# A change to a kernel

A Trainium2 kernel in raw Bass. Each change is traced through the code before it is run; then its result is given, and at the end why.

## The inputs

The reference program's inputs, by name, type and shape:

~~~text
x: float32 [8, 2048, 128]
adj: int32 [2048, 2048]
L0_gnn_W: float32 [128, 128]
L0_gnn_a: float32 [256, 1]
L0_gnn_node_weights: float32 [2048]
L0_gnn_node_bias: float32 [2048]
L0_gnn_ln_gamma: float32 [128]
L0_gnn_ln_beta: float32 [128]
L1_gnn_W_q: float32 [128, 128]
L1_gnn_W_k: float32 [128, 128]
L1_gnn_W_v: float32 [128, 128]
L1_gnn_W_o: float32 [128, 128]
L1_gnn_b_o: float32 [128]
L2_gnn_W_self: float32 [128, 128]
L2_gnn_b_self: float32 [128]
L2_gnn_W_neigh: float32 [128, 128]
L2_gnn_b_neigh: float32 [128]
L3_gnn_W: float32 [128, 128]
L3_gnn_a: float32 [256, 1]
~~~

## The kernel

This version passes the check below. Parts that the changes do not touch are left out, as marked.

~~~python
from contextlib import ExitStack
import concourse.bass as bass
from concourse import mybir
ALU = mybir.AluOpType
ACT = mybir.ActivationFunctionType
AX = mybir.AxisListType
F32 = mybir.dt.float32
F16 = mybir.dt.float16
BF16 = mybir.dt.bfloat16
I32 = mybir.dt.int32
P = 128
B = 8
N = 2048
F = 128
T = N // P
HEADS = 4
HD = F // HEADS
BANK = 512
CH = N // BANK
# ... lines 20 to 22 left out
SHIFT_UNIT = 1024.0
class Scope:
    used_sems = []
    def __init__(self, nc, stack, name):
        self.nc, self.stack, self.name = nc, stack, name
    def sb(self, name, shape, dtype=F32):
        return self.stack.enter_context(self.nc.sbuf_tensor(f"{self.name}_{name}", shape, dtype))
    def ps(self, name, shape, dtype=F32):
        return self.stack.enter_context(self.nc.psum_tensor(f"{self.name}_{name}", shape, dtype))
    def sem(self, name):
        sem = self.nc.alloc_semaphore(name=f"{self.name}_{name}")
        self.used_sems.append(sem)
        return sem
    def block(self):
        return self.stack.enter_context(self.nc.Block())
# ... lines 38 to 41 left out
def node_tiles(dram, b):
    return dram[bass.ds(b, 1)].rearrange("one (p t) f -> p (one t f)", p=P)
def flat(buf):
    return buf.rearrange("p t f -> p (t f)")
# ... lines 46 to 69 left out
        def take(n):
            self.used, a = self.used + n, self.used
            return words[:, a:a + n]
# ... lines 73 to 77 left out
        self.span, self.low, self.high = take(B), take(B), take(B)
# ... lines 79 to 93 left out
        nc.vector.tensor_scalar(self.ext_diag, keep["ident"][0:2 * B, 0:2 * B], self.ext_col, None, ALU.mult).then_inc(self.diag_done, 1)
# ... lines 95 to 107 left out
        low, high = self.low.unsqueeze(2).to_broadcast(by_batch), self.high.unsqueeze(2).to_broadcast(by_batch)
# ... lines 109 to 125 left out
        nc.tensor.transpose(self.ext_ps, self.ext, keep["ident"][:]).then_inc(self.ext_turned, 1)
# ... lines 127 to 129 left out
        nc.tensor.transpose(self.rows_ps, self.factor.rearrange("p b t -> p (b t)"), keep["ident"][:]).then_inc(self.rows_turned, 1)
# ... lines 131 to 133 left out
def masks_and_nodes0(nc, io, keep):
    E = F + 2
# ... lines 136 to 141 left out
        mbias = s.sb("mbias", [P, 2, N], BF16)
        x = [s.sb(f"x{k}", [P, T, F]) for k in range(2)]
        hn = [s.sb(f"hn{k}", [P, T, F]) for k in range(2)]
        hT = s.sb("hT", [P, N])
# ... lines 146 to 153 left out
        products = s.sb("products", [P, 2, F])
# ... lines 155 to 167 left out
        scale = s.sb("scale", [P, T, P])
# ... lines 169 to 175 left out
        tp_ps = s.ps("tp_ps", [P, 2, BANK])
        pj_ps = s.ps("pj_ps", [P, 2, BANK])
        weights_in, consts_ready, ident_ready = s.sem("weights_in"), s.sem("consts_ready"), s.sem("ident_ready")
        adj_loaded, x_loaded = [s.sem(f"adj_loaded{k}") for k in range(2)], [s.sem(f"x_loaded{k}") for k in range(2)]
# ... lines 180 to 187 left out
        x_normed, h_turned, hT_kept = s.sem("x_normed"), s.sem("h_turned"), s.sem("hT_kept")
# ... lines 189 to 201 left out
        def last(b):
            return isinstance(b, int) and b == B - 1
        def first(b):
            return isinstance(b, int) and b == 0
# ... lines 206 to 229 left out
            def turn(b, k, half):
                if not isinstance(b, int) or b < B - 3:
                    sp.wait_ge(x_normed, CH * (b + 2))
                    load_x(b + 3, 1 - k)
                if not late(b):
                    load_masks(b + 2)
                if not first(b) and not last(b):
                    store_h(b - 1)
# ... lines 238 to 275 left out
            def turn(b, k, half):
                if not first(b):
                    root_h(b - 1)
                if not late(b):
                    root_x(b + 2)
# ... lines 281 to 378 left out
                nc.vector.tensor_tensor(tile_of[:], keep["ident"][0:96, 0:T], keep["ident"][0:96, 32:32 + T], ALU.add).then_inc(nb_split, 1)
                dve.wait_ge(nb_split, 2)
                nc.vector.tensor_tensor(nb_left[:], nb[:], nb_part[:, 0, :], ALU.subtract).then_inc(nb_split, 1)
                nc.vector.tensor_tensor(tile_of[:], tile_of[:], keep["ident"][0:96, 64:64 + T], ALU.add).then_inc(nb_split, 1)
# ... lines 383 to 388 left out
            def turn(b, k, half):
                if not first(b):
                    stats_h(b - 1, 1 - k)
                if not last(b):
                    mask(b + 1, 0)
                if not late(b):
                    stats_x(b + 2, k, half + 1)
                if not last(b):
                    mask(b + 1, 1)
                else:
                    affine(b - 2)
                if not first(b):
                    scores(b - 1, 1 - k)
                if not late(b):
                    shift_of_x(b + 2)
                    if not first(b):
                        affine(b - 1)
# ... lines 406 to 501 left out
            def turn_nodes(b, k, q):
                pe.wait_ge(x_normed, CH * b + q + 1)
                pe.wait_ge(hT_kept, CH * b + q + 1)
                nc.tensor.matmul(tp_ps[:, q % 2, :], ones[0:96, :], nb_spread[:, 4 * q:4 * q + 4, :].rearrange("k t p -> k (t p)"),
                                 start=True, stop=False, skip_group_check=True)
                for t in range(4 * q, 4 * q + 4):
                    mm = nc.tensor.matmul(tp_ps[:, q % 2, (t % 4) * P:(t % 4 + 1) * P], hn[k][:, t, :], scale[:, t, :],
                                          start=False, stop=True, skip_group_check=True)
                mm.then_inc(h_turned, 1)
# ... lines 511 to 516 left out
            def turn(b, k, half):
                turn_nodes(b, k, 0)
                turn_nodes(b, k, 1)
                project(b, 0)
                project(b, 1)
                turn_nodes(b, k, 2)
                project(b, 2)
                turn_nodes(b, k, 3)
                project(b, 3)
                project(b, 4)
                project(b, 5)
                if not last(b):
                    turn_mask(b + 1, 0)
                    turn_mask(b + 1, 1)
# ... lines 531 to 534 left out
            nc.tensor.transpose(tp_ps[0:96, 0, 0:P], nb_parts[:].rearrange("p k t -> p (k t)"), keep["ident"][:]).then_inc(nb_turned, 1)
# ... lines 536 to 545 left out
def gat_attention(nc, io, keep, name, x_in, x_out, residual_elu):
    HALF = N // 2
    IT = HALF // P
    STEPS = 4 * T
    PB = 4
    FIN = (10, 12, 14)
    STAGES = 3 if residual_elu else 1
    with ExitStack() as stack:
# ... lines 554 to 557 left out
        row = s.sb("row", [P, 2, N])
# ... lines 559 to 565 left out
        h_loaded, x_loaded = [s.sem(f"h_loaded{k}") for k in range(2)], [s.sem(f"x_loaded{k}") for k in range(2)]
# ... lines 567 to 585 left out
            def load(b, k):
                load_row(b, k, 0)
                load_h(b, k)
                load_row(b, k, 1)
                load_x(b, k)
            def store(b, half, n):
                if residual_elu:
                    sp.wait_ge(o_ready, n + 1)
                else:
                    sp.wait_ge(drained, n + 2)
                sp.dma_start(half_rows(x_out, b, half), flat(o[:])).then_inc(o_stored[half], 16)
# ... lines 597 to 611 left out
        def _(dve):
# ... lines 613 to 647 left out
            with dve.Fori(0, B // 2) as i:
                for g in range(STEPS):
                    k, half, jt = g // (2 * T), g // T % 2, g % T
# ... lines 651 to 654 left out
                    cols = slice(half * HALF, (half + 1) * HALF)
                    nc.vector.scalar_tensor_tensor(out=w[:, g % PB, :], in0=row[:, k, cols], scalar=keep["s2_08"][:, bass.ds(b, 1), jt],
                                                   in1=keep["mask_t"][:, jt, cols], op0=ALU.max, op1=ALU.mult).then_inc(w_ready, 1)
# ... lines 658 to 668 left out
        def _(act):
            def scale_h(b, k, loads):
                act.wait_ge(h_loaded[k], 16 * loads)
                nc.scalar.copy(value[:, k:k + 1, :], keep["s2_02"][:, bass.ds(b, 1), :]).then_inc(value_kept, 1)
                act.wait_ge(value_kept, b + 1)
                for t in range(T):
                    last = nc.scalar.activation(hv[:, k, t, :], h[:, k, t, :], ACT.Copy, scale=value[:, k, t:t + 1])
                    if t % 4 == 3:
                        last.then_inc(h_scaled, 1)
            def exp_y(n):
# ... lines 679 to 682 left out
                nc.scalar.activation(e[:], e[:], ACT.Relu, bias=1.0, scale=-1.0).then_inc(e_ready, 1)
            act.sem_inc(e_ready, 1)
            scale_h(0, 0, 1)
            with act.Fori(0, B // 2) as i:
# ... lines 687 to 694 left out
                with act.If(i < B // 2 - 1):
                    act.wait_ge(weighed, STEPS * i + 2 * T + PB)
                    scale_h(nc.s_assert_within(2 * i + 2, 0, B - 1, skip_runtime_bounds_check_because="only before the last i"), 0, i + 2)
# ... lines 698 to 702 left out
        def _(pe):
            pe.sem_inc(weighed, PB)
            with pe.Fori(0, B // 2) as i:
                for g in range(STEPS):
                    k, half, jt = g // (2 * T), g // T % 2, g % T
                    if g % (2 * T) < T and jt % 4 == 0:
                        pe.wait_ge(h_scaled, 4 * (2 * i + k) + jt // 4 + 1)
                    if jt == 0:
                        pe.wait_ge(drained, 4 * i + g // T + 1)
                    pe.wait_ge(w_ready, STEPS * i + g + 1)
                    for it in range(IT):
# ... lines 714 to 883 stand in the diff
    BODY = 2 * STEPS
    CHUNKS = 2 * CH
    RT = T // CH
    UNITS = RT * CH
    TURN = UNITS // 4
    SLOTS = UNITS + 1
    PB, LAG = 4, 3
    SB, MB = 2, 2
# ... lines 892 to 957 stand in the diff
                for a in range(2):
                    head = 2 * u + a
                    sp.dma_start(io["heads_t"][bass.ds(b, 1), head * HD:(head + 1) * HD, rows].rearrange("one p n -> p (one n)"),
                                 oe[2 * HD * a:2 * HD * a + HD, c % 2, :]).then_inc(o_stored[c % 2], 16)
                    sp.dma_start(io["sums"][bass.ds(b, 1), head:head + 1, rows].rearrange("one p n -> p (one n)"),
                                 oe[2 * HD * a + HD:2 * HD * a + HD + 1, c % 2, :]).then_inc(o_stored[c % 2], 16)
            for b in range(B):
                more = b < B - 1
# ... lines 966 to 994 stand in the diff
                pe.wait_ge(mx_taken, SLOTS * chunk + k + 1)
                if n < 0:
                    mm = nc.tensor.transpose(mx_ps[0:2 * RT, buf, 0, 0:P], mrow[:], keep["ident"][:])
                else:
                    t, kc = RT * c + n // CH, n % CH
                    for a in range(2):
                        hi = slice(a * HD, (a + 1) * HD)
                        mm = nc.tensor.matmul(mx_ps[:, buf, a, :], qs[u][a][hi, t * P:(t + 1) * P], ks[u][a][hi, kc * BANK:(kc + 1) * BANK],
                                              start=True, stop=True)
                mm.then_inc(mx_scored, 1)
            def weigh(g, i):
                u, c, jt = g // STEPS, g // T, g % T
                if jt == 0:
                    pe.wait_ge(o_kept, 2 * CH * i + c + 1)
                if g % STEPS == 0:
                    pe.wait_ge(v_loaded[u], 16 * (i + 1))
                if g in mine:
                    pe.wait_ge(masked_dve, len(mine) * i + mine.index(g) + 1)
                else:
                    pe.wait_ge(masked_pool, (BODY - len(mine)) * i + g - sum(m < g for m in mine) + 1)
                for a in range(2):
                    mm = nc.tensor.matmul(o_ps[2 * HD * a:2 * HD * a + HD + 1, c % 2, :], v[u][:, jt, a, :], w[:, g % PB, a, :],
# ... lines 1017 to 1028 stand in the diff
                    c, jt = r // T, r % T
                    on, tu, tc = target(g // T)
                    chunk = CHUNKS * i + g // T + 2
                    if jt == 0 and tc == 0 and chunk < CHUNKS * B:
                        pe.wait_ge(qk_loaded[tu], LOADS * (i + on + 1))
                    mine_now = of_step(jt)
                    slot(mine_now[0], chunk, tu, tc)
                    if jt == 0:
                        pe.wait_ge(shift_placed, 32 * (CHUNKS * i + g // T + 1))
                    for a in range(2):
                        n = 2 * g + a
                        pe.wait_ge(exp_done, 2 * BODY * i + (n + 1 if n else SB))
                        nc.tensor.matmul(sc_ps[:, n % SB, :], ks[u][a][:, jt * P:(jt + 1) * P],
                                         qs[u][a][:, c * BANK:(c + 1) * BANK], start=True, stop=True).then_inc(scored, 1)
                    if g >= LAG:
                        weigh(g - LAG, i)
                    elif i > 0:
                        weigh(BODY + g - LAG, i - 1)
                    for k in mine_now[1:]:
                        slot(k, chunk, tu, tc)
            for g in range(BODY - LAG, BODY):
# ... lines 1050 to 1058 stand in the diff
                    dve.wait_ge(mx_scored, due)
                    dve.wait_ge(shift_stored, 16 * (chunk - 1))
                    nc.vector.tensor_scalar(mshift[:], mx_ps[0:2 * RT, buf, 0, 0:P], -1.0 / SHIFT_UNIT, None,
                                            ALU.mult).then_inc(shift_ready, 1)
                    dve.wait_ge(shift_ready, chunk)
                    dve.sem_inc(mx_taken, 1)
                else:
                    dve.wait_ge(*masks)
                    dve.wait_ge(mx_scored, due)
                    t, kc = RT * c + n // CH, n % CH
                    for a in range(2):
                        last = nc.vector.tensor_tensor_reduce(out=mx_ps[:, buf, a, :], in0=mx_ps[:, buf, a, :],
                                                              in1=mbias[:, t, kc * BANK:(kc + 1) * BANK], scale=1.0, scalar=-3.0e38,
                                                              op0=ALU.add, op1=ALU.max,
                                                              accum_out=mx[:, parity, a * RT + n // CH, kc:kc + 1])
                    last.then_inc(mx_taken, 1)
                if k == SLOTS - 1:
                    dve.wait_ge(mx_taken, SLOTS * (chunk + 1) + MB)
                    nc.vector.tensor_reduce(mrow[:], mx[:, parity], AX.X, ALU.max).then_inc(rows_done, 1)
            def mask(g, i):
                if g in mine:
                    c, jt = g // T % CH, g % T
                    dve.wait_ge(exp_done, 2 * (BODY * i + g + 1) + SB)
# ... lines 1082 to 1094 stand in the diff
                        mask(g - 1, i)
                    for k in of_step(g % T):
                        slot(k, CHUNKS * i + g // T + 2, target(g // T)[2], g // T % 2, (mbias_loaded, 16 * (T - 2 * RT)))
                mask(BODY - 1, i)
        @block.scalar
        def _(act):
            def keep_rows(c, i):
                act.wait_ge(weighed, BODY * i + (c + 1) * T + PB)
                act.wait_ge(o_stored[c % 2], 64 * (CH * i + c // 2))
                for a in range(2):
                    rows = slice(2 * HD * a, 2 * HD * a + HD + 1)
                    ins = nc.scalar.copy(oe[rows, c % 2, :], o_ps[rows, c % 2, :])
                ins.then_inc(o_kept, 1)
            act.sem_inc(exp_done, SB)
            act.sem_inc(o_kept, 2)
            for i in range(B):
                for g in range(BODY):
                    act.wait_ge(weighed, BODY * i + g + 1)
                    for a in range(2):
                        n = 2 * g + a
                        act.wait_ge(scored, 2 * BODY * i + n + 1)
                        nc.scalar.activation(w[:, g % PB, a], sc_ps[:, n % SB], ACT.Exp, scale=SCALE).then_inc(exp_done, 1)
# ... lines 1117 to 1122 left out
        def _(pool):
            for i in range(B):
                for g in range(BODY):
                    if g in mine:
                        continue
                    c, jt = g // T % CH, g % T
                    pool.wait_ge(exp_done, 2 * (BODY * i + g + 1) + SB)
# ... lines 1130 to 1135 stand in the diff
    TH = len(THREES)
    PAIRS = T // 2
    PARTS = HEADS + 1
    CHAIN = NORM_STEPS + 1
    with ExitStack() as stack:
        s = Scope(nc, stack, "p2")
        all_sums = s.sb("all_sums", [P, BANK])
        ot, rz = s.sb("ot", [P, N]), s.sb("rz", [P, N])
        x1 = s.sb("x1", [P, T, F])
        x2 = [s.sb(f"x2{k}", [P, T, F]) for k in range(2)]
        hn = s.sb("hn", [P, T, F])
        hT = s.sb("hT", [P, N])
        g = [s.sb(f"g{k}", [P, T, 2, F], F16) for k in range(2)]
        own = [s.sb(f"own{k}", [P, T, F]) for k in range(2)]
        x3 = [s.sb(f"x3{k}", [P, T, F]) for k in range(2)]
        hT3 = s.sb("hT3", [P, N])
# ... lines 1152 to 1163 left out
        bias = s.sb("bias", [P, T, F])
# ... lines 1165 to 1168 left out
        sum_ps = s.ps("sum_ps", [P, 2, BANK])
        y_ps = s.ps("y_ps", [P, BANK])
        tp_ps = s.ps("tp_ps", [P, 2, BANK])
        g_ps = s.ps("g_ps", [P, 2, 2, 2 * F])
        h_ps = s.ps("h_ps", [P, BANK])
        bo_in, wo_in, biases_in, wns_in, w3_in = s.sem("bo_in"), s.sem("wo_in"), s.sem("biases_in"), s.sem("wns_in"), s.sem("w3_in")
        consts_ready, bias_ready, bo_done = s.sem("consts_ready"), s.sem("bias_ready"), s.sem("bo_done")
# ... lines 1176 to 1180 left out
        chain2, rooted2, normed2, turned2, hT_kept = (s.sem("chain2"), s.sem("rooted2"), s.sem("normed2"), s.sem("turned2"),
                                                      s.sem("hT_kept"))
        g_done, hi_done, lo_done, own_done = s.sem("g_done"), s.sem("hi_done"), s.sem("lo_done"), s.sem("own_done")
# ... lines 1184 to 1196 left out
        def first(b):
            return isinstance(b, int) and b == 0
        def last(b):
            return isinstance(b, int) and b == B - 1
# ... lines 1201 to 1210 left out
                sp.dma_start(flat(x1[:]), node_tiles(io["x1"], b)).then_inc(x1_loaded, 16)
# ... lines 1212 to 1217 left out
            def turn(b, k):
                if not (isinstance(b, int) and b >= B - 2):
                    sp.wait_ge(y_done, CH * (b + 2))
                    load_heads(b + 2)
                    sp.wait_ge(x2_done, CH * (b + 2))
                    load_x1(b + 2)
                if not first(b):
                    store_h(b - 1)
                store_x3(b, k)
# ... lines 1227 to 1266 left out
            def turn(b, k):
                if not last(b):
                    root2(b + 1)
                root3(b)
# ... lines 1271 to 1352 left out
                nc.vector.tensor_scalar(bo_part[0][:], bo_part[0][:], keep["ident"][:, 0:1], None, ALU.mult).then_inc(bo_done, 1)
                dve.wait_ge(bo_done, 5)
                for k in (1, 2):
                    nc.vector.scalar_tensor_tensor(out=bo_part[0][:], in0=bo_part[k][:], scalar=keep["ident"][:, k:k + 1], in1=bo_part[0][:],
                                                   op0=ALU.mult, op1=ALU.add).then_inc(bo_done, 1)
# ... lines 1358 to 1398 left out
            nc.vector.tensor_copy(hn[:, 0:CH, :].rearrange("p c (h d) -> p c h d", d=HD), keep["ident"][:, 0:HEADS * CH].rearrange("p (h c) -> p c h", c=CH)
                                  .unsqueeze(3).to_broadcast([P, CH, HEADS, HD])).then_inc(sel_ready, 1)
# ... lines 1401 to 1469 left out
            def high(b, k, r):
                act.wait_ge(g_done, PAIRS * b + r + 1)
                nc.scalar.copy(g[k][:, 2 * r:2 * r + 2, 0, :], g_ps[:, r % 2, :, 0:F]).then_inc(hi_done, 1)
# ... lines 1473 to 1558 left out
                    mm = nc.tensor.transpose(tp_ps[:, q % 2, (t % 4) * P:(t % 4 + 1) * P], hn[:, t, :], keep["ident"][:])
# ... lines 1560 to 1587 left out
                    mm = nc.tensor.transpose(tp_ps[:, q % 2, (t % 4) * P:(t % 4 + 1) * P], hn[:, t, :], keep["ident"][:])
# ... lines 1589 to 1673 left out
        io[name] = nc.dram_tensor(name, shape, dtype, kind="Internal").ap()
    with ExitStack() as stack:
        s = Scope(nc, stack, "keep")
        keep = {"mask_t": s.sb("mask_t", [P, T, N], BF16), "ident": s.sb("ident", [P, P]),
                "ident16": s.sb("ident16", [P, P], BF16)}
# ... lines 1679 to 1706 left out
    arrays, io = {}, {}
    for name, a in laid.items():
        arrays[f"in_{name}"] = a = _np.ascontiguousarray(a)
        io[name] = nc.dram_tensor(f"in_{name}", a.shape, _mybir.dt.from_np(a.dtype), kind="ExternalInput").ap()
# ... lines 1711 to 1714 left out
~~~

## The check

Each version is built for the chip and then run in the instruction-level simulator with its race detector on. The run must end, and the outputs must be finite and agree with the reference within bounds. A version can fail by a data race, a semaphore race, a deadlock, NaN or inf, wrong values, a read of memory that it has not written, or a refusal by the build. The simulator fills memory that was never written with NaN and refuses most reads of bytes that still belong to an earlier tile.

## Change 1, to the kernel above

~~~diff
--- before.py
+++ after.py
@@ -714,170 +714,293 @@
                         mm = nc.tensor.matmul(tile(half, it), w[:, g % PB, it * P:(it + 1) * P], hv[:, k, jt, :],
                                               start=(jt == 0 and it % 3 == 0), stop=(jt == T - 1), skip_group_check=True)
                     mm.then_inc(weighed, 1)
+class HeadState:
+    def __init__(self, s):
+        self.mbias = s.sb("mbias", [P, T, N], BF16)
+        self.qs = [[s.sb(f"qs{u}{a}", [3 * HD + 1, N], F16) for a in range(2)] for u in range(2)]
+        self.ks = [[s.sb(f"ks{u}{a}", [3 * HD + 1, N], F16) for a in range(2)] for u in range(2)]
+        self.v = [s.sb(f"v{u}", [P, T, 2, HD + 1]) for u in range(2)]
+        self.mx = s.sb("mx", [P, 2, 2 * T // CH, CH])
+        self.mrow = s.sb("mrow", [P, 2 * T // CH])
+        self.mshift = s.sb("mshift", [2 * T // CH, P], F16)
+        self.mbias_early, self.mbias_loaded = s.sem("mbias_early"), s.sem("mbias_loaded")
+        self.qk_loaded, self.v_loaded = [s.sem(f"qk_loaded{u}") for u in range(2)], [s.sem(f"v_loaded{u}") for u in range(2)]
+        self.rows_done, self.shift_ready = s.sem("rows_done"), s.sem("shift_ready")
+        self.shift_stored, self.shift_placed = s.sem("shift_stored"), s.sem("shift_placed")
+    def load(self, sp, io, b, u):
+        for a in range(2):
+            head = slice((2 * u + a) * HD, (2 * u + a + 1) * HD)
+            for row, m in ((a, "k_hi"), (1 - a, "k_lo"), (2, "k_hi")):
+                sp.dma_start(self.ks[u][a][row * HD:(row + 1) * HD, :],
+                             io[m][bass.ds(b, 1), head, :].rearrange("one p n -> p (one n)")).then_inc(self.qk_loaded[u], 16)
+            for row, m in ((0, "q_hi"), (1, "q_hi"), (2, "q_lo")):
+                sp.dma_start(self.qs[u][a][row * HD:(row + 1) * HD, :],
+                             io[m][bass.ds(b, 1), head, :].rearrange("one p n -> p (one n)")).then_inc(self.qk_loaded[u], 16)
+    def load_v(self, sp, io, b, u):
+        sp.dma_start(self.v[u][:].rearrange("p t a d -> p (t a d)"),
+                     io["v"][bass.ds(b, 1), u].rearrange("one p n -> p (one n)")).then_inc(self.v_loaded[u], 16)
+    def place_shift(self, sp, io, chunk, u, c):
+        half = T // CH
+        sp.wait_ge(self.shift_ready, chunk + 1)
+        sp.dma_start(io["shifts"][:], self.mshift[:]).then_inc(self.shift_stored, 16)
+        sp.wait_ge(self.shift_stored, 16 * (chunk + 1))
+        for a in range(2):
+            sp.dma_start(self.qs[u][a][3 * HD:3 * HD + 1, c * BANK:(c + 1) * BANK],
+                         io["shifts"][a * half:(a + 1) * half, :].rearrange("(o t) p -> o (t p)", o=1)).then_inc(self.shift_placed, 16)
 def nodes1(nc, io, keep):
+    with ExitStack() as stack:
+        hs = HeadState(Scope(nc, stack, "a1"))
+        nodes1_and_first_maxima(nc, io, keep, hs)
+        heads(nc, io, keep, hs)
+def nodes1_and_first_maxima(nc, io, keep, hs):
+    RT = T // CH
+    UNITS = RT * CH
+    TURN = UNITS // 4
+    FIRST = 2
+    units = [(0, n) for n in range(UNITS)] + [(1, n) for n in (*range(TURN), -1, *range(TURN, UNITS))]
+    quarters = CH * (B - FIRST)
+    def due(b, q):
+        j = CH * (b - FIRST) + q
+        return range(j * len(units) // quarters, (j + 1) * len(units) // quarters) if b >= FIRST else range(0)
     with ExitStack() as stack:
         s = Scope(nc, stack, "p1")
         x = [s.sb(f"x{k}", [P, T, F]) for k in range(2)]
-        hn = s.sb("hn", [P, T, F])
-        hT = s.sb("hT", [P, N])
+        hT = s.sb("hT", [P, 2, BANK])
         wqk = [s.sb("wq", [P, F]), s.sb("wk", [P, F])]
         wv = s.sb("wv", [P, F])
-        hi = [[s.sb(f"{m}_hi{k}", [P, N], F16) for m in "qk"] for k in range(2)]
-        lo = [[s.sb(f"{m}_lo{k}", [P, N], F16) for m in "qk"] for k in range(2)]
-        v = [s.sb(f"v{k}", [P, 2, T, 2, HD + 1]) for k in range(2)]
+        hi, lo = s.sb("hi", [P, 2, 2, BANK], F16), s.sb("lo", [P, 2, 2, BANK], F16)
+        v = s.sb("v", [P, 2, 2, 4, 2, HD + 1])
         st = s.sb("st", [P, T, 6])
         tmp = s.sb("tmp", [P, 4, T])
         rstd, shift, minus_half = s.sb("rstd", [P, T]), s.sb("shift", [P, T]), s.sb("minus_half", [P, T])
         tp_ps = s.ps("tp_ps", [P, 2, BANK])
-        qk_ps = s.ps("qk_ps", [P, 4, BANK])
-        v_ps = s.ps("v_ps", [P, 2, BANK])
+        qk_ps = s.ps("qk_ps", [P, 3, BANK])
+        v_ps = s.ps("v_ps", [P, BANK])
+        mx_ps = s.ps("mx_ps", [P, 2, BANK])
         weights_in, consts_ready, x_loaded = s.sem("weights_in"), s.sem("consts_ready"), [s.sem(f"x_loaded{k}") for k in range(2)]
         chain, rooted, normed, turned, hT_kept = s.sem("chain"), s.sem("rooted"), s.sem("normed"), s.sem("turned"), s.sem("hT_kept")
-        qk_done, hi_done, lo_done, v_done, v_kept = (s.sem("qk_done"), s.sem("hi_done"), s.sem("lo_done"), s.sem("v_done"),
-                                                     s.sem("v_kept"))
+        qk_done, hi_done, lo_done, v_done = s.sem("qk_done"), s.sem("hi_done"), s.sem("lo_done"), s.sem("v_done")
+        v_kept = [s.sem(f"v_kept{g}") for g in range(2)]
         stored = [s.sem(f"stored{k}") for k in range(2)]
+        mx_scored, mx_taken = s.sem("mx_scored"), s.sem("mx_taken")
         block = s.block()
         CHAIN = NORM_STEPS + 1
         QK = 2 * CH
-        def turns(eng, first, turn, last):
-            first()
-            with eng.Fori(0, B // 2 - 1) as i:
-                turn(2 * i, 0, i)
-                turn(2 * i + 1, 1, i)
-            turn(B - 2, 0, B // 2 - 1)
-            last(B - 1, 1, B // 2 - 1)
-        def last_two(i):
-            return isinstance(i, int) and i == B // 2 - 1
+        PARTS = 5
         @block.sync
         def _(sp):
-            def load(b, k):
-                sp.dma_start(flat(x[k][:]), node_tiles(io["x1"], b)).then_inc(x_loaded[k], 16)
-            def store(b, k, i):
-                sp.wait_ge(hi_done, QK * (b + 1))
-                sp.wait_ge(lo_done, QK * (b + 1))
-                for part, names in ((hi[k], ("q_hi", "k_hi")), (lo[k], ("q_lo", "k_lo"))):
-                    for buf, m in zip(part, names):
-                        sp.dma_start(io[m][bass.ds(b, 1)].rearrange("one p n -> p (one n)"), buf[:]).then_inc(stored[k], 16)
-                sp.wait_ge(v_kept, CH * (b + 1) + 2)
-                sp.dma_start(io["v"][bass.ds(b, 1)].rearrange("one g p n -> p (one g) n"),
-                             v[k][:].rearrange("p g t a d -> p g (t a d)")).then_inc(stored[k], 16)
-            def first():
-                load(0, 0)
-                load(1, 1)
-                for buf, m in ((wqk[0], "L1_gnn_W_q"), (wqk[1], "L1_gnn_W_k"), (wv, "L1_gnn_W_v")):
-                    sp.dma_start(buf[:], io[m][:]).then_inc(weights_in, 16)
-            def turn(b, k, i):
-                if not last_two(i):
-                    sp.wait_ge(normed, CH * (b + 1))
-                    load(b + 2, k)
-                store(b, k, i)
-            turns(sp, first, turn, store)
+            def load(b):
+                sp.dma_start(flat(x[b % 2][:]), node_tiles(io["x1"], b)).then_inc(x_loaded[b % 2], 16)
+            def store(b, q):
+                n, k, cols = CH * b + q, q % 2, slice(q * BANK, (q + 1) * BANK)
+                sp.wait_ge(hi_done, 2 * (n + 1))
+                sp.wait_ge(lo_done, 2 * (n + 1))
+                for part, names in ((hi, ("q_hi", "k_hi")), (lo, ("q_lo", "k_lo"))):
+                    for a, m in enumerate(names):
+                        sp.dma_start(io[m][b:b + 1, :, cols].rearrange("one p n -> p (one n)"), part[:, k, a, :]).then_inc(stored[k], 16)
+                for g in range(2):
+                    sp.wait_ge(v_kept[g], n + 1)
+                sp.dma_start(io["v"][b:b + 1].rearrange("one g p (q n) -> p (one g) q n", q=CH)[:, :, q],
+                             v[:, k].rearrange("p g t a d -> p g (t a d)")).then_inc(stored[k], 16)
+            def load_mbias(t):
+                sp.dma_start(hs.mbias[:, t, :], io["mask_bias"][t * P:(t + 1) * P, :]).then_inc(
+                    hs.mbias_early if t < 2 * RT else hs.mbias_loaded, 16)
+            load(0)
+            for buf, m in ((wqk[0], "L1_gnn_W_q"), (wqk[1], "L1_gnn_W_k"), (wv, "L1_gnn_W_v")):
+                sp.dma_start(buf[:], io[m][:]).then_inc(weights_in, 16)
+            load(1)
+            for t in range(2 * RT):
+                load_mbias(t)
+            for b in range(B):
+                for q in range(CH):
+                    if q == 0 and 1 <= b < B - 1:
+                        sp.wait_ge(turned, CH * b)
+                        load(b + 1)
+                    store(b, q)
+                    if b >= 2 and q % 2 == 1 and (b - 2) * 2 + q // 2 < T - 2 * RT:
+                        load_mbias(2 * RT + (b - 2) * 2 + q // 2)
+                    if b == 1 and q == 0:
+                        for k in range(2):
+                            sp.wait_ge(stored[k], 16 * PARTS * 2)
+                        hs.load(sp, io, 0, 0)
+                        hs.load_v(sp, io, 0, 0)
+                    if b == 2 and q == 0:
+                        hs.load(sp, io, 0, 1)
+                        hs.load_v(sp, io, 0, 1)
+            hs.place_shift(sp, io, 0, 0, 0)
             for k in range(2):
-                sp.wait_ge(stored[k], 80 * B // 2)
+                sp.wait_ge(stored[k], 16 * PARTS * CH * B // 2)
+            sp.wait_ge(hs.shift_placed, 32)
         @block.gpsimd
         def _(pool):
             nc.gpsimd.memset(minus_half[:], -0.5).then_inc(consts_ready, 1)
-            for k in range(2):
-                nc.gpsimd.memset(v[k][:], 1.0).then_inc(consts_ready, 1)
-            pool.wait_ge(consts_ready, 3)
-            with pool.Fori(0, B) as b:
+            nc.gpsimd.memset(v[:], 1.0).then_inc(consts_ready, 1)
+            for u in range(2):
+                for a in range(2):
+                    pool.wait_ge(consts_ready, 2 + 2 * u + a)
+                    nc.gpsimd.memset(hs.ks[u][a][3 * HD:3 * HD + 1, :], SHIFT_UNIT).then_inc(consts_ready, 1)
+            pool.wait_ge(consts_ready, 6)
+            for b in range(B):
+                if b > 0:
+                    pool.wait_ge(normed, CH * b)
                 norm_root(nc, pool, tmp, minus_half[:], rstd[:], chain, b * CHAIN + NORM_STEPS, rooted)
         @block.vector
         def _(dve):
-            def stats(b, k, i):
-                dve.wait_ge(x_loaded[k], 16 * (i + 1))
+            def stats(b):
+                dve.wait_ge(x_loaded[b % 2], 16 * (b // 2 + 1))
                 for t in range(T):
-                    last = nc.vector.bn_stats(st[:, t, :], x[k][:, t, :])
+                    last = nc.vector.bn_stats(st[:, t, :], x[b % 2][:, t, :])
                 last.then_inc(chain, 1)
                 dve.wait_ge(chain, b * CHAIN + 1)
-                dve.wait_ge(normed, CH * b)
+                if b > 0:
+                    dve.wait_ge(normed, CH * b)
                 norm_stats(nc, dve, st, tmp, chain, b * CHAIN + 1)
             def shifts(b):
                 norm_shift(nc, dve, tmp, rstd[:], shift[:], chain, rooted, b + 1)
-            def split(b, k, i, q):
+            def split(b, q):
+                n, k = CH * b + q, q % 2
                 for a in range(2):
-                    c = 2 * q + a
-                    dve.wait_ge(hi_done, QK * b + c + 1)
-                    nc.vector.tensor_tensor(lo[k][a][:, q * BANK:(q + 1) * BANK], qk_ps[:, c % 4, :],
-                                            hi[k][a][:, q * BANK:(q + 1) * BANK], ALU.subtract).then_inc(lo_done, 1)
-                dve.wait_ge(v_done, CH * b + q + 1)
-                for g in range(2):
-                    ins = nc.vector.tensor_copy(v[k][:, g, 4 * q:4 * q + 4, :, 0:HD],
-                                                v_ps[:, q % 2, :].rearrange("p (t g a d) -> p g t a d", g=2, a=2, d=HD)[:, g])
-                ins.then_inc(v_kept, 1)
-            def first():
-                stats(0, 0, 0)
-                shifts(0)
-            def turn(b, k, i, more=True):
-                if more:
-                    stats(b + 1, 1 - k, i + k)
-                dve.wait_ge(stored[k], 80 * i)
-                split(b, k, i, 0)
-                if more:
-                    shifts(b + 1)
-                for q in range(1, CH):
-                    split(b, k, i, q)
-            dve.sem_inc(v_kept, 2)
-            dve.wait_ge(consts_ready, 3)
-            turns(dve, first, turn, lambda b, k, i: turn(b, k, i, False))
+                    c = 2 * n + a
+                    dve.wait_ge(hi_done, c + 1)
+                    nc.vector.tensor_tensor(lo[:, k, a, :], qk_ps[:, c % 3, :], hi[:, k, a, :], ALU.subtract).then_inc(lo_done, 1)
+                dve.wait_ge(v_done, n + 1)
+                nc.vector.tensor_copy(v[:, k, 1, :, :, 0:HD],
+                                      v_ps[:].rearrange("p (t g a d) -> p g t a d", g=2, a=2, d=HD)[:, 1]).then_inc(v_kept[1], 1)
+            def take(i):
+                chunk, n = units[i]
+                dve.wait_ge(mx_scored, i + 1)
+                if n < 0:
+                    nc.vector.tensor_scalar(hs.mshift[:], mx_ps[0:2 * RT, 0, 0:P], -1.0 / SHIFT_UNIT, None,
+                                            ALU.mult).then_inc(hs.shift_ready, 1)
+                    dve.wait_ge(hs.shift_ready, 1)
+                    dve.sem_inc(mx_taken, 1)
+                    return
+                if i == 0:
+                    dve.wait_ge(hs.mbias_early, 16 * 2 * RT)
+                t, kc = RT * chunk + n // CH, n % CH
+                for a in range(2):
+                    last = nc.vector.tensor_tensor_reduce(out=mx_ps[:, a, :], in0=mx_ps[:, a, :],
+                                                          in1=hs.mbias[:, t, kc * BANK:(kc + 1) * BANK], scale=1.0, scalar=-3.0e38,
+                                                          op0=ALU.add, op1=ALU.max,
+                                                          accum_out=hs.mx[:, chunk, a * RT + n // CH, kc:kc + 1])
+                last.then_inc(mx_taken, 1)
+                if n == UNITS - 1:
+                    dve.wait_ge(mx_taken, i + 1)
+                    nc.vector.tensor_reduce(hs.mrow[:], hs.mx[:, chunk], AX.X, ALU.max).then_inc(hs.rows_done, 1)
+            dve.wait_ge(consts_ready, 2)
+            stats(0)
+            shifts(0)
+            for b in range(B):
+                if b + 1 < B:
+                    stats(b + 1)
+                for q in range(CH):
+                    if CH * b + q >= 2:
+                        dve.wait_ge(stored[q % 2], 16 * PARTS * ((CH * b + q) // 2))
+                    split(b, q)
+                    if q == 0 and b + 1 < B:
+                        shifts(b + 1)
+                    for i in due(b, q):
+                        take(i)
         @block.scalar
         def _(act):
-            def norm(b, k, q):
+            def norm(b, q):
                 if q == 0:
                     act.wait_ge(chain, (b + 1) * CHAIN)
+                k = b % 2
                 for t in range(4 * q, 4 * q + 4):
-                    last = nc.scalar.activation(hn[:, t, :], x[k][:, t, :], ACT.Relu, bias=shift[:, t:t + 1], scale=rstd[:, t:t + 1])
+                    last = nc.scalar.activation(x[k][:, t, :], x[k][:, t, :], ACT.Relu, bias=shift[:, t:t + 1], scale=rstd[:, t:t + 1])
                 last.then_inc(normed, 1)
-            def first():
-                for q in range(CH):
-                    norm(0, 0, q)
             def keep_hT(b, q):
                 act.wait_ge(turned, CH * b + q + 1)
-                nc.scalar.copy(hT[:, q * BANK:(q + 1) * BANK], tp_ps[:, q % 2, :]).then_inc(hT_kept, 1)
-            def turn(b, k, i, more=True):
-                act.wait_ge(stored[k], 80 * i)
+                if CH * b + q >= 2:
+                    act.wait_ge(v_done, CH * b + q - 1)
+                nc.scalar.copy(hT[:, q % 2, :], tp_ps[:, q % 2, :]).then_inc(hT_kept, 1)
+            def high(b, q):
+                n, k = CH * b + q, q % 2
+                if n >= 2:
+                    act.wait_ge(stored[k], 16 * PARTS * (n // 2))
+                for a in range(2):
+                    c = 2 * n + a
+                    act.wait_ge(qk_done, c + 1)
+                    nc.scalar.copy(hi[:, k, a, :], qk_ps[:, c % 3, :]).then_inc(hi_done, 1)
+            def keep_v(b, q):
+                n, k = CH * b + q, q % 2
+                act.wait_ge(v_done, n + 1)
+                nc.scalar.copy(v[:, k, 0, :, :, 0:HD],
+                               v_ps[:].rearrange("p (t g a d) -> p g t a d", g=2, a=2, d=HD)[:, 0]).then_inc(v_kept[0], 1)
+            act.wait_ge(consts_ready, 2)
+            for q in range(CH):
+                norm(0, q)
+            for b in range(B):
                 keep_hT(b, 0)
                 for q in range(CH):
+                    high(b, q)
                     if q + 1 < CH:
                         keep_hT(b, q + 1)
-                    if q >= 1 and more:
-                        norm(b + 1, 1 - k, q - 1)
-                    for a in range(2):
-                        c = 2 * q + a
-                        act.wait_ge(qk_done, QK * b + c + 1)
-                        nc.scalar.copy(hi[k][a][:, q * BANK:(q + 1) * BANK], qk_ps[:, c % 4, :]).then_inc(hi_done, 1)
-                if more:
-                    norm(b + 1, 1 - k, CH - 1)
-            act.sem_inc(hT_kept, 2)
-            turns(act, first, turn, lambda b, k, i: turn(b, k, i, False))
+                    keep_v(b, q)
+                    if q >= 1 and b + 1 < B:
+                        norm(b + 1, q - 1)
+                if b + 1 < B:
+                    norm(b + 1, CH - 1)
         @block.tensor
         def _(pe):
             def turn_nodes(b, q):
-                pe.wait_ge(normed, CH * b + q + 1)
-                pe.wait_ge(hT_kept, CH * b + q + 1)
+                n = CH * b + q
+                pe.wait_ge(normed, n + 1)
+                if n >= 2:
+                    pe.wait_ge(hT_kept, n - 1)
                 for t in range(4 * q, 4 * q + 4):
-                    mm = nc.tensor.transpose(tp_ps[:, q % 2, (t % 4) * P:(t % 4 + 1) * P], hn[:, t, :], keep["ident"][:])
+                    mm = nc.tensor.transpose(tp_ps[:, q % 2, (t % 4) * P:(t % 4 + 1) * P], x[b % 2][:, t, :], keep["ident"][:])
                 mm.then_inc(turned, 1)
-            def batch(b):
-                turn_nodes(b, 0)
+            def products(b, q):
+                n = CH * b + q
+                pe.wait_ge(hT_kept, n + 1)
+                for a in range(2):
+                    c = 2 * n + a
+                    if c >= 3:
+                        pe.wait_ge(lo_done, c - 2)
+                    nc.tensor.matmul(qk_ps[:, c % 3, :], wqk[a][:], hT[:, q % 2, :], start=True, stop=True).then_inc(qk_done, 1)
+            def values(b, q):
+                n = CH * b + q
+                if n >= 1:
+                    for g in range(2):
+                        pe.wait_ge(v_kept[g], n)
+                for t in range(4):
+                    mm = nc.tensor.matmul(v_ps[:, t * P:(t + 1) * P], hT[:, q % 2, t * P:(t + 1) * P], wv[:], start=True, stop=True)
+                mm.then_inc(v_done, 1)
+            def score(i):
+                chunk, n = units[i]
+                if i >= 1:
+                    pe.wait_ge(mx_taken, i)
+                if n < 0:
+                    pe.wait_ge(hs.rows_done, 1)
+                    nc.tensor.transpose(mx_ps[0:2 * RT, 0, 0:P], hs.mrow[:], keep["ident"][:]).then_inc(mx_scored, 1)
+                    return
+                if i == 0:
+                    pe.wait_ge(hs.qk_loaded[0], 16 * 12)
+                t, kc = RT * chunk + n // CH, n % CH
+                for a in range(2):
+                    part = slice(a * HD, (a + 1) * HD)
+                    mm = nc.tensor.matmul(mx_ps[:, a, :], hs.qs[0][a][part, t * P:(t + 1) * P], hs.ks[0][a][part, kc * BANK:(kc + 1) * BANK],
+                                          start=True, stop=True)
+                mm.then_inc(mx_scored, 1)
+            pe.wait_ge(weights_in, 16 * 3)
+            for b in range(B):
+                if b == 0:
+                    turn_nodes(0, 0)
                 for q in range(CH):
+                    products(b, q)
                     if q + 1 < CH:
                         turn_nodes(b, q + 1)
-                    pe.wait_ge(hT_kept, CH * b + q + 3)
-                    for a in range(2):
-                        c = 2 * q + a
-                        pe.wait_ge(lo_done, QK * b + max(c - 3, 0))
-                        nc.tensor.matmul(qk_ps[:, c % 4, :], wqk[a][:], hT[:, q * BANK:(q + 1) * BANK], start=True,
-                                         stop=True).then_inc(qk_done, 1)
-                    pe.wait_ge(v_kept, CH * b + q + 1)
-                    for t in range(4 * q, 4 * q + 4):
-                        mm = nc.tensor.matmul(v_ps[:, q % 2, (t % 4) * P:(t % 4 + 1) * P], hT[:, t * P:(t + 1) * P], wv[:],
-                                              start=True, stop=True)
-                    mm.then_inc(v_done, 1)
-            pe.wait_ge(weights_in, 16 * 3)
-            with pe.Fori(0, B) as b:
-                batch(b)
-def head_attention(nc, io, keep):
+                    for i in due(b, q):
+                        score(i)
+                        break
+                    values(b, q)
+                    if q + 1 == CH and b + 1 < B:
+                        turn_nodes(b + 1, 0)
+                    for i in due(b, q)[1:]:
+                        score(i)
+def heads(nc, io, keep, hs):
     SCALE = float(HD) ** -0.5
     K = 3 * HD
     STEPS = CH * T
@@ -892,66 +1015,31 @@
     mine = [g for g in range(BODY) if g % 4 == 1]
     with ExitStack() as stack:
         s = Scope(nc, stack, "a1")
-        mbias = s.sb("mbias", [P, T, N], BF16)
-        qs = [[s.sb(f"qs{u}{a}", [K + 1, N], F16) for a in range(2)] for u in range(2)]
-        ks = [[s.sb(f"ks{u}{a}", [K + 1, N], F16) for a in range(2)] for u in range(2)]
-        v = [s.sb(f"v{u}", [P, T, 2, HD + 1]) for u in range(2)]
+        mbias, qs, ks, v, mx, mrow, mshift = hs.mbias, hs.qs, hs.ks, hs.v, hs.mx, hs.mrow, hs.mshift
+        mbias_loaded, qk_loaded, v_loaded = hs.mbias_loaded, hs.qk_loaded, hs.v_loaded
+        rows_done, shift_ready, shift_stored, shift_placed = hs.rows_done, hs.shift_ready, hs.shift_stored, hs.shift_placed
         w = s.sb("w", [P, PB, 2, BANK])
-        mx = s.sb("mx", [P, 2, 2 * RT, CH])
-        mrow = s.sb("mrow", [P, 2 * RT])
-        mshift = s.sb("mshift", [2 * RT, P], F16)
         oe = s.sb("oe", [2 * (HD * 2), 2, BANK])
         sc_ps = s.ps("sc_ps", [P, SB, BANK])
         mx_ps = s.ps("mx_ps", [P, MB, 2, BANK])
         o_ps = s.ps("o_ps", [P, 2, BANK])
-        mbias_early, mbias_loaded, units_ready = s.sem("mbias_early"), s.sem("mbias_loaded"), s.sem("units_ready")
-        qk_loaded, v_loaded = [s.sem(f"qk_loaded{u}") for u in range(2)], [s.sem(f"v_loaded{u}") for u in range(2)]
         scored, exp_done, masked_pool, masked_dve, weighed = (s.sem("scored"), s.sem("exp_done"), s.sem("masked_pool"),
                                                               s.sem("masked_dve"), s.sem("weighed"))
-        mx_scored, mx_taken, rows_done = s.sem("mx_scored"), s.sem("mx_taken"), s.sem("rows_done")
-        shift_ready, shift_stored, shift_placed = s.sem("shift_ready"), s.sem("shift_stored"), s.sem("shift_placed")
+        mx_scored, mx_taken = s.sem("mx_scored"), s.sem("mx_taken")
         o_kept, o_stored = s.sem("o_kept"), [s.sem(f"o_stored{k}") for k in range(2)]
         block = s.block()
-        def load(sp, b, u):
-            for a in range(2):
-                head = slice((2 * u + a) * HD, (2 * u + a + 1) * HD)
-                for row, m in ((a, "k_hi"), (1 - a, "k_lo"), (2, "k_hi")):
-                    sp.dma_start(ks[u][a][row * HD:(row + 1) * HD, :],
-                                 io[m][bass.ds(b, 1), head, :].rearrange("one p n -> p (one n)")).then_inc(qk_loaded[u], 16)
-                for row, m in ((0, "q_hi"), (1, "q_hi"), (2, "q_lo")):
-                    sp.dma_start(qs[u][a][row * HD:(row + 1) * HD, :],
-                                 io[m][bass.ds(b, 1), head, :].rearrange("one p n -> p (one n)")).then_inc(qk_loaded[u], 16)
-        def load_v(sp, b, u):
-            sp.dma_start(v[u][:].rearrange("p t a d -> p (t a d)"),
-                         io["v"][bass.ds(b, 1), u].rearrange("one p n -> p (one n)")).then_inc(v_loaded[u], 16)
         LOADS = 16 * 12
         def target(c):
             return (c + 2) // CHUNKS, (c + 2) % CHUNKS // CH, (c + 2) % CH
-        def slots(first):
-            return list(range(-1, UNITS)) if first else [*range(TURN), -1, *range(TURN, UNITS)]
+        slots = [*range(TURN), -1, *range(TURN, UNITS)]
         def of_step(jt):
-            return [k for k, n in enumerate(slots(False)) if (TURN if n < 0 else n) == jt]
+            return [k for k, n in enumerate(slots) if (TURN if n < 0 else n) == jt]
         def wanted(n, chunk):
             return chunk < CHUNKS * B or chunk == CHUNKS * B and n in (-1, *range(TURN))
         def ring(k, chunk_parity):
             return (k + chunk_parity) % MB
-        def place_shift(sp, chunk, u, c):
-            sp.wait_ge(shift_ready, chunk + 1)
-            sp.dma_start(io["shifts"][:], mshift[:]).then_inc(shift_stored, 16)
-            sp.wait_ge(shift_stored, 16 * (chunk + 1))
-            for a in range(2):
-                sp.dma_start(qs[u][a][K:K + 1, c * BANK:(c + 1) * BANK],
-                             io["shifts"][a * RT:(a + 1) * RT, :].rearrange("(o t) p -> o (t p)", o=1)).then_inc(shift_placed, 16)
         @block.sync
         def _(sp):
-            load(sp, 0, 0)
-            for t in range(T):
-                sp.dma_start(mbias[:, t, :], io["mask_bias"][t * P:(t + 1) * P, :]).then_inc(
-                    mbias_early if t < 2 * RT else mbias_loaded, 16)
-            load_v(sp, 0, 0)
-            load(sp, 0, 1)
-            load_v(sp, 0, 1)
-            place_shift(sp, 0, 0, 0)
             def store(b, c):
                 sp.wait_ge(o_kept, 2 * CH * b + c + 1 + 2)
                 u, rows = c // CH, slice(c % CH * BANK, (c % CH + 1) * BANK)
@@ -966,29 +1054,29 @@
                 for c in range(CHUNKS):
                     if c == CH and more:
                         sp.wait_ge(scored, 2 * (BODY * b + STEPS))
-                        load(sp, b + 1, 0)
+                        hs.load(sp, io, b + 1, 0)
                     if c >= 1:
                         store(b, c - 1)
                     elif b > 0:
                         store(b - 1, CHUNKS - 1)
                         sp.wait_ge(weighed, BODY * b + PB)
-                        load_v(sp, b, 1)
+                        hs.load_v(sp, io, b, 1)
                     if more or c < CHUNKS - 1:
-                        place_shift(sp, CHUNKS * b + c + 1, (c + 1) % CHUNKS // CH, (c + 1) % CH)
+                        hs.place_shift(sp, io, CHUNKS * b + c + 1, (c + 1) % CHUNKS // CH, (c + 1) % CH)
                     if c == CH and more:
                         sp.wait_ge(weighed, BODY * b + STEPS + PB)
-                        load_v(sp, b + 1, 0)
+                        hs.load_v(sp, io, b + 1, 0)
                 if more:
                     sp.wait_ge(scored, 2 * BODY * (b + 1))
-                    load(sp, b + 1, 1)
+                    hs.load(sp, io, b + 1, 1)
             store(B - 1, CHUNKS - 1)
             for u in range(2):
                 sp.wait_ge(o_stored[u], 64 * CH * B)
         @block.tensor
         def _(pe):
-            def slot(k, chunk, u, c, first=False):
-                n, buf = slots(first)[k], ring(k, c % 2)
-                if n < 0 and first or not wanted(n, chunk):
+            def slot(k, chunk, u, c):
+                n, buf = slots[k], ring(k, c % 2)
+                if not wanted(n, chunk):
                     return
                 if n < 0:
                     pe.wait_ge(rows_done, chunk)
@@ -1017,12 +1105,7 @@
                                           start=(jt == 0), stop=(jt == T - 1))
                 mm.then_inc(weighed, 1)
             pe.sem_inc(weighed, PB)
-            pe.sem_inc(mx_scored, 1)
-            pe.wait_ge(qk_loaded[0], LOADS)
-            for chunk in range(2):
-                for k in range(SLOTS):
-                    slot(k, chunk, 0, chunk, chunk == 0)
-            pe.wait_ge(units_ready, 4)
+            pe.sem_inc(mx_scored, 2 * SLOTS)
             for i in range(B):
                 for g in range(BODY):
                     u, r = g // STEPS, g % STEPS
@@ -1050,9 +1133,9 @@
                 weigh(g, B - 1)
         @block.vector
         def _(dve):
-            def slot(k, chunk, c, parity, masks, first=False):
-                n, buf = slots(first)[k], ring(k, c % 2)
-                if n < 0 and first or not wanted(n, chunk):
+            def slot(k, chunk, c, parity, masks):
+                n, buf = slots[k], ring(k, c % 2)
+                if not wanted(n, chunk):
                     return
                 due = SLOTS * chunk + k + 1
                 if n < 0:
@@ -1082,13 +1165,7 @@
                     nc.vector.tensor_tensor(w[:, g % PB], w[:, g % PB],
                                             keep["mask_t"][:, jt, c * BANK:(c + 1) * BANK].unsqueeze(1).to_broadcast([P, 2, BANK]),
                                             ALU.mult).then_inc(masked_dve, 1)
-            dve.sem_inc(mx_taken, MB + 1)
-            for u in range(2):
-                for a in range(2):
-                    nc.vector.memset(ks[u][a][K:K + 1, :], SHIFT_UNIT).then_inc(units_ready, 1)
-            for chunk in range(2):
-                for k in range(SLOTS):
-                    slot(k, chunk, chunk, chunk, (mbias_early, 16 * 2 * RT), chunk == 0)
+            dve.sem_inc(mx_taken, 2 * SLOTS + MB)
             for i in range(B):
                 for g in range(BODY):
                     if g >= 1:
@@ -1130,6 +1207,8 @@
                     nc.gpsimd.tensor_tensor(w[:, g % PB], w[:, g % PB],
                                             keep["mask_t"][:, jt, c * BANK:(c + 1) * BANK].unsqueeze(1).to_broadcast([P, 2, BANK]),
                                             ALU.mult).then_inc(masked_pool, 1)
+def head_attention(nc, io, keep):
+    pass
 def nodes2(nc, io, keep):
     E = F + 2
     THREES = [range(t, min(t + 3, T)) for t in range(0, T, 3)]
~~~

### Trace

1. Hunks in order.
 - `HeadState` takes over `mbias`, `qs`, `ks`, `v`, `mx`, `mrow`, `mshift`, their semaphores, and `load`, `load_v`, `place_shift`.
 - `nodes1` opens that state, runs `nodes1_and_first_maxima`, then `heads`.
 - p1: `x` is normalised in place; `hT`, `hi`, `lo`, `v` become two-slot rings; `qk_ps` has 3 banks, `v_ps` 1, and `mx_ps` 2 is new. Loops are unrolled.
 - p1 sync also issues mask-bias loads, head loads of batch 0, and `place_shift(0)`.
 - `heads` drops the prologue, `units_ready` and the first-chunk variants, and presets `mx_scored` and `mx_taken`.
 - `head_attention` becomes `pass`.

2. Space. HeadState per partition: 65536 + 16384 + 16384 + 8448 + 256 + 32 + 256 = 107296 B. Visible keep: 65536 + 512 + 256, plus `s2_08` and `s2_02` at 512 each if stored as [P, B, T] fp32: 67328. p1: x 16384, hT 4096, weights 1536, hi and lo 8192, v 4224, st 384, tmp 256, small 132: 35204. The sum is 209828, against about 208 KiB: about 3,000 B remain. Other keep entries are left out, so the total is not fully closed. PSUM is 2+3+1+2 = 8 banks, exactly full. In `heads` p1 is released; `w` 16384 and `oe` 4096 fit, and its PSUM is 2+4+2 = 8.

3. x ring. `load(b + 1)` waits `turned >= CH * b`. For b=1, x[0] is overwritten after turned 4, all of batch 0. For b=6, batch 7 enters x[1] after turned 24, all of batches 0 to 5, which includes batch 5. ACT normalises in place after `chain >= (b+1)*CHAIN`, and that count follows the statistics read of x. Pool waits `normed >= CH * b` before the next `rstd`. The reuse closes.

4. hT and tp. With n=4b+q, `turn_nodes` at n=2 waits hT_kept 1, so tp bank 0 has been copied. `keep_hT` at n=2 waits v_done 1, so hT[0] has been read by `values(0)`, and products came earlier on PE. At n=31: hT_kept 30 and v_done 30 name item 29, the previous user of slot 1. Correct.

5. qk. c=3 reuses bank 0 and waits lo_done 1; c=63 waits 61, naming c=60 of bank 0. DVE's subtract waits `hi_done >= c+1`, so ACT's read of that bank finishes before DVE's. The tensor inputs are one PSUM and one SBUF.

6. Output rings. ACT and DVE both wait `stored[k] >= 80*(n//2)`. At n=2 that is 80, from store 0 only, because store 2 needs the new `hi_done`. PARTS=5 matches four q/k DMAs plus one v DMA. Can in-flight increments of a later store fill the count? No: that store is issued only after both `hi_done` and `lo_done` of its slot, both behind the earlier wait. The final 16*5*4*8/2 = 1280 equals 16 stores per parity times 80.

7. Early head loads. At b=1, q=0, after `store(1,0)`, sync waits 160 on both semaphores. stored[0] can receive 240, but `high(1,0)` waited 160 before store(1,0) could issue, so 160 already covers stores n=0 and n=2. stored[1] has exactly 160 from n=1 and n=3. Batch 0 is therefore in DRAM before the reads. `qk_loaded[0]` gets 12 DMAs, and score 0 waits 192.

8. Row 96 of `ks`: Pool writes it, while DMAs write rows 0..95 and p1 scores read rows 0..63. The memsets are chained through consts_ready 2,3,4,5, ending at 6. DVE and ACT wait 2, which only the first two memsets can supply. `v` ones precede the copies that fill 0:HD.

9. Units. len(units)=16+17=33 and quarters=24. j=0 gives range(0,1), j=12 gives range(16,17), j=23 gives range(31,33). Does the extra unit lock? `score(32)` waits mx_taken 32; take(31) comes after split of quarter 31, which needs v_done 32. PE calls `values` before `due[1:]`, so it proceeds. For the first unit, the previous take depends on values already issued. No cycle appears.

10. Shift. take(15) makes rows_done 1. Unit 20 is (1,-1): PE waits mx_taken 20 and rows_done 1, transposes [128,8] into mx_ps[0:8,0,0:128], and DVE writes mshift. DVE's wait on `shift_ready` precedes its `sem_inc(mx_taken,1)`. take(32) waits mx_taken 33 before rewriting mrow, whose PE reader finished at mx_scored 21. Sync then stores and places the shift and waits 32.

11. Masks: t<8 go early, with a wait for 128. Later, b=2..5 with odd q gives indices 0..7, so t=8..15 and mbias_loaded 128. `heads` waits 128 in its slots. Batch 0 u=1 loads may remain in flight past the block, but the target with tc=0, tu=1 waits qk_loaded[1] 192, and `weigh` waits v_loaded.

12. `heads` presets. Old mx_scored after the prologue was 1+16+17=34, now `2 * SLOTS`=34. Old mx_taken was 3+33=36, now 34+2=36. Chunk 2, k=0 on PE waits 35, k=1 waits 36, k=2 waits 37 and needs one take. DVE's due is 35, above the preset. rows_done is 2 when chunk 2's turn slot waits 2; shift_stored 16 permits the mshift rewrite. Chunk parities 0 and 1 agree with `hs.mx[:, chunk]`. The old `units_ready` and first `qk_loaded[0]` waits are replaced by the p1 waits and the block's end.

13. v_ps, now one bank. ACT reads the g=0 columns in `keep_v` and DVE the g=1 columns in `split`, each after `v_done >= n+1`. Nothing orders the two reads. PE rewrites the bank only after both `v_kept[g] >= n`, so no write overlaps either read, and no value is at risk in byte terms. The Trainium skill's PSUM page says ScalarE-read against VectorE-read in one bank and quadrant also raises PSUM_COLLISION on silicon, disjoint columns included. That is a real chip hazard. Whether the simulator's detector reports two reads as a bank conflict is not settled by the printed lines: its stated race is on accesses to the same memory, and these are disjoint reads.

14. The v store. `v[:, k]` gives [128,2,264]; the DRAM view splits 1056 into q=4, n=264, indexed `[:, :, q]`, also [128,2,264]. v_ps's (t g a d)=4*2*2*32=512 matches [128,4,2,32] on both sides. Shapes agree.

15. Weighing. Counters, rings, chunk handover and deadlock order all close. The riskiest new access is the shared read of `v_ps`: its overwrite is closed by `pe.wait_ge(v_kept[g], n)` for both g, while the read pair stays unordered. The narrow SBUF margin is second. A pass is forecast, with a bank conflict the leading alternative.

Verdict before the run: it passes the check (chance of passing: 68 in 100).

### Result

The version failed with a data race.

~~~text
PsumBankConflict: PSUM bank conflict (core 0): Activation READ(p1_v_ps) and the earlier DVE READ(p1_v_ps) both use PSUM bank 5, partitions 0-31, and nothing orders them: the earlier instruction is DVE instruction #949 and engine Activation is only synchronized with DVE instructions through #924.
Prior Instruction I-4273 : DVE TensorCopy wait:S[p1_v_done]>=1 out=[dt.float32@p1_v_set+264:[[1056, 128], [33, 8], [1, 32]]] in=[dt.float32@p1_v_ps_set+64:[[512, 128], [128, 4], [1, 64]]]  update:S[p1_v_kept1]++1
Current Instruction I-4806 : ACT TensorCopy wait:S[p1_v_done]>=1 out=[dt.float32@p1_v_set:[[1056, 128], [33, 8], [1, 32]]] in=[dt.float32@p1_v_ps_set:[[512, 128], [128, 4], [1, 64]]]  update:S[p1_v_kept0]++1
~~~

## Trying a fix

Step 13 found this pair unordered: ACT I-4806 and DVE I-4273 both wait only p1_v_done>=1 and read p1_v_ps in bank 5. DVE needs a wait on v_kept[0] before its copy; that count already follows ACT's read, so no new semaphore is needed.

~~~diff
--- before.py
+++ after.py
@@ -865,4 +865,5 @@
                     nc.vector.tensor_tensor(lo[:, k, a, :], qk_ps[:, c % 3, :], hi[:, k, a, :], ALU.subtract).then_inc(lo_done, 1)
                 dve.wait_ge(v_done, n + 1)
+                dve.wait_ge(v_kept[0], n + 1)
                 nc.vector.tensor_copy(v[:, k, 1, :, :, 0:HD],
                                       v_ps[:].rearrange("p (t g a d) -> p g t a d", g=2, a=2, d=HD)[:, 1]).then_inc(v_kept[1], 1)
~~~

DVE now reads v_ps after ACT's copy has completed, and PE still waits both v_kept counts before rewriting the bank. ACT reaches keep_v(b, q) without needing the DVE copy of the same quarter: its needs are products, turn_nodes and norms from earlier work, so no cycle appears. No memory is added. The main risk is a later fault that this early stop hid, in the shift hand-over or the heads presets. Chance of passing: 77 in 100.

The patched version passed the check.

The run confirms that the added `dve.wait_ge(v_kept[0], n + 1)` cures the conflict and builds no deadlock; the patched version was not run on a chip. It gives up the overlap of the two copies within a quarter. The forecast's "its needs are products, turn_nodes and norms from earlier work" is incomplete: `keep_v` also needs `values`, which waits for DVE's copy of the previous quarter.

## Why change 1 failed

The deciding rule is on the PSUM page of the Trainium skill: two engines must be kept apart per bank and quadrant, reads against reads and disjoint columns included. Before the change, DVE alone copied both g halves out of `v_ps`, so no second reader existed. If the two copies overlapped on a chip, the page gives PSUM_COLLISION and mostly wrong data for the colliding reads.

The trace in hindsight. Step 13 found the exact pair and cited the rule, then set it aside: "its stated race is on accesses to the same memory, and these are disjoint reads." It left the detector's answer open, but the check as printed states no limit to accesses of the same memory, and its "no value is at risk in byte terms" passes over the wrong data that the page gives for colliding reads. Step 15 repeated the error by weighing an unordered pair as a pass.

Step 5 had already applied the needed test to `qk_ps`: DVE's subtract waits `hi_done`, so ACT's read is over. The same question put to `v_ps` finds two waits on `v_done` and no `v_kept` wait on either reader.

Step 2 miscounts: `rstd`, `shift` and `minus_half` are each [P, T] fp32, 192 B together and not 132, so p1 takes 35264 B, the sum is 209888 and about 2,900 B remain. Step 2 left the total open, because other `keep` entries are not printed; that the version was built and run shows that the tiles fit. The message bears on steps 13 and 15; the patched version's pass agrees with the conclusions on space, counters and deadlock.

To carry over. When a change lets two engines access the same bank and quadrant of PSUM, reads included, look for waits, direct or through another engine, that order the two accesses; a shared wait on the matmul and disjoint columns do not suffice.
